# A change to a kernel

A Trainium2 kernel in raw Bass. Each change is traced through the code before it is run; then its result is given, and at the end why.

## The inputs

From the reference program:

~~~python
kernel_name = 'mk_seq_postln_d2_jaxref_r8_7d7fbb'
~~~

The reference program's inputs, by name, type and shape:

~~~text
L0_attn_x: float32 [4, 512, 256]
L0_attn_q_kernel: float32 [256, 256]
L0_attn_k_kernel: float32 [256, 64]
L0_attn_v_kernel: float32 [256, 64]
L0_attn_out_kernel: float32 [256, 256]
L0_ffn_router_w: float32 [8, 256]
L0_ffn_gate_up_proj: float32 [8, 256, 1024]
L0_ffn_down_proj: float32 [8, 512, 256]
L0_ffn_shared_gate_w: float32 [256, 512]
L0_ffn_shared_up_w: float32 [256, 512]
L0_ffn_shared_down_w: float32 [512, 256]
L1_attn_W_qkv: float32 [768, 256]
L1_attn_b_qkv: float32 [768]
L1_attn_W_out: float32 [256, 256]
L1_attn_b_out: float32 [256]
L1_ffn_w_up_q: int32 [1024, 256]
L1_ffn_w_up_scale: float32 [1024, 4]
L1_ffn_b_up: float32 [1024]
L1_ffn_w_up_lora_a: float32 [256, 16]
L1_ffn_w_up_lora_b: float32 [16, 1024]
L1_ffn_w_down_q: int32 [256, 1024]
L1_ffn_w_down_scale: float32 [256, 16]
L1_ffn_b_down: float32 [256]
L1_ffn_w_down_lora_a: float32 [1024, 16]
L1_ffn_w_down_lora_b: float32 [16, 256]
~~~

## The kernel

This version passes the check below. Parts that the changes do not touch are left out, as marked.

~~~python
from contextlib import ExitStack
import numpy as np
import concourse.bass as bass
from concourse import mybir
F32 = mybir.dt.float32
BF16 = mybir.dt.bfloat16
I32 = mybir.dt.int32
U32 = mybir.dt.uint32
ALU = mybir.AluOpType
ACT = mybir.ActivationFunctionType
AX = mybir.AxisListType
P = 128
B = 4
S = 512
C = 256
NC_ = C // P
NT = S // P
TT = B * NT
NH = 16
HD = C // NH
KV0 = 4
QK0 = C + KV0 * HD
QKV0 = C + 2 * KV0 * HD
E = 8
FE = 512
NF = FE // P
MT = TT + E - 1
HID = 1024
NK = HID // P
RANK = 16
BLOCK = 64
HG = NH // 4
STACK = 6 * HD
UNITS = 3
WIDE = 4
OPENING = ("max", 0)
LN_EPS = 1e-5
RMS_EPS = 1e-6
NEG = -1e30
MAXES = [(qt, h, 4 // (qt + 1) if qt < 2 else 1) for half in range(2) for qt in range(NT)
         for h in range(NH // 2 * half, NH // 2 * (half + 1), 4 // (qt + 1) if qt < 2 else 1)]
A_START = """X0 X1 Q0 Q1 Q2 Q3 rp0 rp1 +X0 +X1 V0 T0 rp2 T1 T2 +Q0 +Q1 +Q2 +Q3 +rp0 +rp1 +rp2"""
A_FIRST = """.rw0 | | | | | +T0 .F0 | >X0 | +T1 | +T2 | .F1 | >X1 | | | .F2 | | |"""
A_SECOND = """-F3 .V0 +Q0 | -P0 | -P1 +Q1 | +Q2 | +Q3 | .F0 +rp0 +rp1 +rp2 | -N0 -N1 | -R0 -Sg0 | -Sg1
-Sg2 -Sg3 | +T0 -Su0 .F1 | +T1 +T2 | -Su1 -Su2 | -Su3 | .F2 | -D0 | -D1 |"""
A_THIRD = """-F3 .V0 +X0 +X1 | +Q0 -P0 | -P1 | +Q1 | +Q2 | .F0 +Q3 +rp0 +rp1 +rp2 | -N0 -N1 | | -Sg0
-Sg1 -R0 -Sg2 -Sg3 | -Su0 .F1 | +T0 | +T1 +T2 -Su1 | -Su2 | -Su3 .F2 | -D0 | -D1 |"""
A_LAST = """.V0 -F3 | | -P0 | -P1 | | .F0 | -N0 | -N1 | -R0 | .F1 | | | | .F2 | | |"""
A_END = """-F3 =Sg0 =Sg1 -P0 -P1 =Sg2 =Sg3 =Su0 -N0 -N1 =Su1 -R0 =Su2 RK0 =Su3 rs0 =D0 -Sg0 =D1 ID0 re0 -Sg1 -Su0 -Su1"""
C_START = """Wb0 Wat0 Wat1 Wat2 *Sg2 *Sg3 *Su2 *Su3 Wq0 Wq1 Wq2 Wo0 cL0 cL1 cE0 *D0 *D1 cX0 cX1 +cL0 +cL1 cQ0 cQ1 cK0 cQ2
cK1 cQ3 cK2 cV0 cK3 cV1 +cE0 Wu0 Wu1 Wu2 Wu3 +cX0 +cX1 +cQ0 +cK0 m m m m +cQ1 +cK1 m m m m m m +cQ2 +cK2 m m m m m m
+cQ3 +cK3 m m m m m m m m m m m m m m m m m m Wd0 m m Wd1 m m Wd2 m m Wd3 m m m m cm0 +cV0 cM0 +cV1"""
C_FIRST = """Wul0 Wdl0 +m +m | Wul1 Wdl1 +m +m +m | Wul2 Wdl2 +m +m +m | Wul3 Wdl3 +m +m +m | .cF0 +m +m | +m +m +m +m | +m +m +m +m
| +m +m +m +m | .cF1 +m +m | +m +m +m +m | +m +m +m +m | +m +m +m +m +m | .cF2 +m +m +m +m | +cm0 +cM0 | >cL0 | >cL1 >cE0 |"""
C_SECOND = """-cF3 +cX0 | -cP0 +cX1 +cQ0 | +cK0 -cP1 +cQ1 | +cK1 +cQ2 | .cF0 +cQ3 +cK2 =cO0 +cK3 | +cV0 +cV1 =cO1
| -cN0 -cN1 -cH0 -cH1 >cL0 | -cH2 -cH3 >cL1 >cE0 +m +m +m +m -cH4 +m +m | .cF1 -cH5 +m +m -cH6 +m +m +m
-cH7 +m | +m +m +m | +m +m +m -cD0 +m +m +m | +m +m -cD1 +m +m +m +m | .cF2 +m +m +m -cD2 +m +m | +m
+m +m +m +m +m +m +m +m +m +m +m | +cm0 +cM0 -cD3 |  |"""
C_THIRD = """-cF3 +cX0 | -cP0 +cX1 +cQ0 | +cK0 -cP1 +cQ1 | +cK1 +cQ2 | .cF0 +cQ3 +cK2 =cO0 +cK3 | +cV0 +cV1 =cO1
| -cN0 -cN1 -cH0 -cH1 | -cH2 -cH3 +m +m +m +m -cH4 +m +m | .cF1 -cH5 +m +m +m -cH6 +m +m +m +m | +m
-cH7 | +m +m +m +m -cD0 +m +m +m | +m +m -cD1 +m +m +m | .cF2 +m +m -cD2 +m +m +m | +m +m +m +m +m
+m +m +m +m +m +m +m +m | +cm0 +cM0 -cD3 |  |"""
C_LAST = """-cF3 | -cP0 | -cP1 | =cO0 | .cF0 =cO1 -cN0 -cN1 | -cH0 -cH1 | -cH2 | -cH3 | .cF1 -cH4 | -cH5 |  |
-cH6 | .cF2 -cH7 | -cD0 | -cD1 | -cO0 |"""
C_END = """-cF3 =cD2 -cP0 -cP1 =cD3 -cN0 -cI0 -cI1 -cI2 -cI3 -cI4 -cN1 -cI5 -cI6 -cI7 =cO1 -cI8 -cI9
-cI10 -cI11 -cD0 -cI12 -cI13 -cD1 -cI14 -cI15 -cO0 -cD2 -cD3 -cO1"""
DVE_ONLY = ("rp", "rs", "re", "V", "F", "cF", "cK", "cL", "cE", "cm", "cO")
def expand(names, b, m):
    steps = []
    for x in names.split():
        sign = x[0] if x[0] in "=-.+>*" else ""
        to = b + {"=": -2, "-": -1, ".": 0, "+": 1, ">": 2, "*": B - 1}[sign] if sign else 0
        x = x[len(sign):]
        if x == "m":
            if to < B:
                steps.append(("max", to, m[0]))
            m[0] += 1
        elif 0 <= to < B:
            kind = x.rstrip("0123456789")
            steps.append((kind, to, int(x[len(kind):])))
    return steps
def attention_order(fills, name):
    steps = []
    last = B * NT * HG - 1
    for b, fill in enumerate(fills):
        m = [0]
        *fill, rest = fill.split("|")
        assert len(fill) == NT * HG and not rest.strip()
        for i, names in enumerate(fill):
            k = b * NT * HG + i
            if k == 0:
                steps.append((name + "S", b, i))
            if k < last:
                steps.append((name + "S", (k + 1) // (NT * HG), (k + 1) % (NT * HG)))
            steps += expand(names, b, m)
            steps.append((name + "P", b, i))
        assert m[0] in (0, len(MAXES)), m
    return steps
def a_order():
    return (expand(A_START, 0, [0]) + attention_order([A_FIRST, A_SECOND, A_THIRD, A_LAST], "att")
            + expand(A_END, B, [0]))
def c_order():
    return (expand(C_START, 0, [0]) + attention_order([C_FIRST, C_SECOND, C_THIRD, C_LAST], "catt")
            + expand(C_END, B, [0]))
def post_ln_layers(nc, ins, out):
    a_steps, c_steps = a_order(), c_order()
    shared = [s for s in a_steps + c_steps if "att" not in s[0] and s[0] not in DVE_ONLY and s[:2] != OPENING]
    unit_no = {s: n for n, s in enumerate(shared)}
    with ExitStack() as ctx:
        words = (nc.sbuf_bytes_remaining() if callable(nc.sbuf_bytes_remaining) else nc.sbuf_bytes_remaining) // 32 * 8 - 8
        arena = ctx.enter_context(nc.sbuf_tensor("arena", [P, words], F32))
        ps = ctx.enter_context(nc.psum_tensor("ps", [P, 8, 512], F32))
        top = [0]
# ... lines 114 to 129 left out
        identb = place([P], BF16)
# ... lines 131 to 138 left out
        x_sb = place([TT, C])
# ... lines 140 to 163 left out
        xs = place([NT, C])
# ... lines 165 to 179 left out
        score = place([NT])
        score_e = place([NT])
# ... lines 182 to 250 left out
        cq_stack = place([2, NH, S], BF16)
# ... lines 252 to 268 left out
        mneg = place([NT, NH])
        mparts = place([NT, 2, NH], BF16)
        m_t = place([S], BF16)
# ... lines 272 to 285 left out
        qscr = nc.dram_tensor("q_stacks_dram", [B, 2, 6, P, S], BF16).ap()
        kscr = nc.dram_tensor("k_stack_dram", [B, 6, KV0 * HD, S], BF16).ap()
        cscr = nc.dram_tensor("stacks_dram", [B, 2, 2, 6, P, S], BF16).ap()
        xs_dram = nc.dram_tensor("xs_dram", [TT * P, C], F32).ap()
        yg_dram = nc.dram_tensor("yg_dram", [MT * P, C], F32).ap()
        def sem(name):
            return ctx.enter_context(nc.semaphore(name))
# ... lines 293 to 350 left out
        m_parts = sem("max_parts_ready")
        s_m = sem("max_rows_loaded")
# ... lines 353 to 357 left out
        v_ones = sem("layer1_v_ones_ready")
        max_full = [sem(f"first_maxima_full{i}") for i in range(WIDE)]
        max_free = [sem(f"first_maxima_free{i}") for i in range(WIDE)]
        o_bias = sem("output_bias_added")
        score_ready = sem("last_scores_ready")
        zeroed = sem("low_rank_rows_zeroed")
        def yrow_of(b):
            return c_a_t.rearrange("p c (h n) -> p (c h) n", n=C) if b == 1 else yrow
        def h_of(b, f):
            if b < B - 1:
                return h_t[:, f, :]
            return h_last[:, f, :] if f < NF // 2 else hid_t[:, f - NF // 2, :]
        def qk_columns(i):
            return slice(C, QK0) if i == 0 else slice(P * (i - 1), P * i)
        def qk_width(i):
            return KV0 * HD if i == 0 else P
        def bank(step):
            return ps[:, 8 - UNITS + unit_no[step] % UNITS, :]
        def take(pe, step):
            if step[:2] == OPENING:
                if step[2] >= WIDE:
                    pe.wait_ge(max_free[step[2] % WIDE], step[2] // WIDE)
                return ps[:, step[2] % WIDE, :]
            u = unit_no[step]
            if u >= UNITS:
                pe.wait_ge(unit_free[u % UNITS], u // UNITS)
            return ps[:, 8 - UNITS + u % UNITS, :]
        def filled(eng, step):
            if step[:2] == OPENING:
                eng.wait_ge(max_full[step[2] % WIDE], step[2] // WIDE + 1)
                return ps[:, step[2] % WIDE, :]
            u = unit_no[step]
            eng.wait_ge(unit_full[u % UNITS], u // UNITS + 1)
            return ps[:, 8 - UNITS + u % UNITS, :]
        def consumed(eng, step):
            if step[:2] == OPENING:
                eng.wait_ge(max_free[step[2] % WIDE], step[2] // WIDE + 1)
                return
            u = unit_no[step]
            eng.wait_ge(unit_free[u % UNITS], u // UNITS + 1)
        def full_of(step):
            if step[:2] == OPENING:
                return max_full[step[2] % WIDE]
            return unit_full[unit_no[step] % UNITS]
        def free_of(step):
            if step[:2] == OPENING:
                return max_free[step[2] % WIDE]
            return unit_free[unit_no[step] % UNITS]
        block = ctx.enter_context(nc.Block())
        head0, headc = NT * HG, NT * HG
        @block.sync
        def _(sp):
            x_rows = ins["x"].rearrange("b (t p) c -> b p t c", p=P)
            sp.dma_start(ident, ins["ident"]).then_inc(s_ident, 16)
            sp.dma_start(x_sb[:, 0:NT, :], x_rows[0]).then_inc(s_x[0], 16)
            sp.dma_start(w_qkv[:, :, 0:C], ins["q_kernel"].rearrange("(c p) n -> p c n", p=P)).then_inc(s_w0, 16)
            sp.dma_start(w_qkv[:, :, C:QK0], ins["k_kernel"].rearrange("(c p) n -> p c n", p=P)).then_inc(s_w0, 16)
# ... lines 415 to 421 left out
            for b in range(1, B):
                sp.dma_start(x_sb[:, NT * b:NT * b + NT, :], x_rows[b]).then_inc(s_x[b], 16)
            sp.dma_start(s_gate, ins["shared_gate_w"].rearrange("(c p) n -> p c n", p=P)).then_inc(s_w1, 16)
            sp.dma_start(s_up, ins["shared_up_w"].rearrange("(c p) n -> p c n", p=P)).then_inc(s_w1, 16)
            sp.dma_start(s_down, ins["shared_down_w"].rearrange("(c p) n -> p c n", p=P)).then_inc(s_w1, 16)
            def layer0_parts(b, i):
                w = qk_width(i)
                for j in range(3):
                    if i == 0:
                        dst, src = kscr[b], parts[0:w, 0, 0:3 - j, :]
                    else:
                        dst, src = qscr[b, i - 1], parts[0:w, i % 2, j:j + 1, :].to_broadcast([w, 3 - j, S])
                    sp.dma_start(dst[(0, 3, 5)[j]:(3, 5, 6)[j]].rearrange("r p n -> p r n"), src).then_inc(s_scr[i % 2], 16)
# ... lines 435 to 452 left out
            def gate_up_load(experts):
                for e in experts:
                    sp.dma_start(gu[:, e, :, :], ins["gate_up_proj"][e].rearrange("(c p) n -> p c n", p=P))\
                      .then_inc(s_gu, 16)
            def xs_store(b):
                sp.wait_ge(xs_ready, b + 1)
                sp.dma_start(xs_dram[S * b:S * (b + 1), :].rearrange("(t p) c -> p t c", p=P), xs).then_inc(s_xs, 16)
# ... lines 460 to 492 left out
            def y_store(j, half):
                sp.wait_ge(y_sb, j + 1)
                sp.dma_start(yg_dram[bass.ds(j * P, P), :], yg[:, half, :]).then_inc(y_st[half], 16)
# ... lines 496 to 502 left out
            for dst, src in ((bv_b, ins["b_qkv"][2 * C:3 * C]), (bo_b, ins["b_out"]), (bd_b, ins["b_down"])):
                sp.dma_start(dst, src.rearrange("(a n) -> a n", a=1).to_broadcast([P, C])).then_inc(s_bias, 16)
            sp.dma_start(k_one_rows, ins["bf16_ones"]).then_inc(kones, 16)
            for step in c_steps:
                n, b, i = step
                if n == "cK":
# ... lines 509 to 518 left out
                    if of_k:
                        if b >= 2 and half == 0:
                            sp.wait_ge(pv_done, head0 * B + headc * (b - 1))
                        for t, dst in ((0, cq_stack), (1, ck_stack)):
                            sp.wait_ge(cs_scr[t], 48 * (2 * b + half + 1))
                            sp.dma_start(dst[0:STACK, b % 2, NH // 2 * half:NH // 2 * (half + 1), :],
                                         cscr[b, t, half].rearrange("r (d h) n -> (r d) h n", d=HD))\
                              .then_inc(cs_stack[half][b % 2], 16)
                elif n == "cM":
                    consumed(sp, step)
                    for j in range(2):
                        sp.dma_start(cq_stack[STACK + j:STACK + j + 1, b % 2, :, :], m_t[NH * j:NH * (j + 1), :])\
                          .then_inc(s_m, 16)
                elif n == "cO":
                    sp.wait_ge(y_ready, 2 * b + i + 1)
                    sp.dma_start(out.rearrange("b (t p) c -> b p t c", p=P)[b][:, 2 * i:2 * i + 2, :],
                                 y2[:, 2 * i:2 * i + 2, :]).then_inc(s_out, 16)
            sp.wait_ge(s_out, 32 * B)
        @block.tensor
        def _(pe):
            def transposes(step, pieces):
                dst = take(pe, step)
                for col, src, idn, rows in pieces:
                    n = src.shape[0]
                    last = nc.tensor.transpose(dst[0:rows, col:col + n], src, idn)
                last.then_inc(full_of(step), 1)
            def products(step, groups):
                dst = take(pe, step)
                for (rows, lo, hi), pairs in groups:
                    for n, (a, w) in enumerate(pairs):
                        last = nc.tensor.matmul(dst[0:rows, lo:hi], a, w, start=(n == 0), stop=(n == len(pairs) - 1))
                last.then_inc(full_of(step), 1)
            def cols(t):
                return slice(P * t, P * (t + 1))
            def shared_expert(step):
                n, b, i = step
                if n == "D":
                    for f in range(NF):
                        consumed(pe, ("Su", b, f))
                    products(step, [((P, C * t, C * (t + 1)), [(h_of(b, f)[:, cols(2 * i + t)], s_down[:, f, :])
                                                              for f in range(NF)]) for t in range(2)])
                else:
                    pe.wait_ge(s_w1, 48)
                    w = s_gate if n == "Sg" else s_up
                    products(step, [((P, 0, S), [(w[:, c, cols(i)], x1_of[b][:, c, :]) for c in range(2)])])
            def xg_turn(j, half, n, i):
                pe.wait_ge(xg_in[half], 16 * (i + 1))
                if n:
                    pe.wait_ge(xgt_sb, j)
                for c in range(2):
                    last = nc.tensor.transpose(ps[:, 4, cols(c)], xg[:, half, cols(c)], ident)
                last.then_inc(xgt_ps, 1)
# ... lines 571 to 646 left out
            def gate_or_up(j, half, n, up, e):
                if not up:
                    pe.wait_ge(xgt_sb, j + 1)
                    if n >= 2:
                        pe.wait_ge(h_done, j - 1)
                for c in range(2):
                    last = nc.tensor.matmul(ps[:, 2 * half + up, :], xg_t[:, half, c, :],
                                            gu[:, e, c, FE * up:FE * (up + 1)], start=(c == 0), stop=(c == 1))
                last.then_inc(u_full if up else g_full, 1)
            def h_turn(j, half, n):
                pe.wait_ge(h_done, j + 1)
                if n:
                    pe.wait_ge(ht_sb, j)
                for f in range(NF):
                    last = nc.tensor.transpose(ps[:, 5, cols(f)], hh[:, half, cols(f)], ident)
                last.then_inc(ht_ps, 1)
            def down(j, half, n, e):
                pe.wait_ge(ht_sb, j + 1)
                if n >= 2:
                    pe.wait_ge(y_sb, j - 1)
                for f in range(NF):
                    last = nc.tensor.matmul(ps[:, 6 + half, 0:C], hh_t[:, half, f, :], dn[:, e, f, :],
                                            start=(f == 0), stop=(f == NF - 1))
                last.then_inc(y_full, 1)
            def expert(j):
                return pe.value_load(ej_i[0:1, bass.ds(j, 1)], min_val=0, max_val=E - 1)
# ... lines 673 to 679 left out
            def tile_body(j, half, n, i, last=0):
                if last < 2:
                    e1 = expert(j + 1)
                    gate_or_up(j + 1, 1 - half, n + 1, 0, e1)
                h_turn(j, half, n)
                if last < 1:
                    xg_turn(j + 2, half, n + 2, i)
                if last < 2:
                    gate_or_up(j + 1, 1 - half, n + 1, 1, e1)
                down(j, half, n, expert(j))
# ... lines 690 to 699 left out
            for step in c_steps:
# ... lines 701 to 745 left out
                elif n == "max":
                    qt, h0, nh = MAXES[i]
                    if i % (len(MAXES) // 2) == 0:
                        pe.wait_ge(cs_stack[h0 // (NH // 2)][b % 2], 32 * (b // 2 + 1))
                    dst = take(pe, step)
                    w = P * (qt + 1)
                    for g in range(nh):
                        nc.tensor.matmul(dst[:, w * g:w * (g + 1)], cq_stack[0:STACK, b % 2, h0 + g, cols(qt)],
                                         ck_stack[0:STACK, b % 2, h0 + g, 0:w], start=True, stop=True)
                        last = nc.tensor.matmul(dst[:, w * g + P * qt:w * (g + 1)], identb, negmask,
                                                start=False, stop=True, skip_group_check=True)
                    last.then_inc(full_of(step), 1)
                elif n == "cM":
                    pe.wait_ge(m_parts, b + 1)
                    dst = take(pe, step).bitcast(BF16)
                    for t in range(NT):
                        last = nc.tensor.transpose(dst[0:2 * NH, cols(t)], mparts[:, t, :, :].rearrange("p a h -> p (a h)"),
                                                   identb)
                    last.then_inc(full_of(step), 1)
                elif n == "cattS":
                    hg, kt = i // NT, i % NT
                    k = head0 * B + headc * b + i
                    if i == 0:
                        pe.wait_ge(s_m, 32 * (b + 1))
                        pe.wait_ge(kones, 16)
                        pe.wait_ge(v_ones, 1)
                    for g in range(4):
                        h = 4 * hg + g
                        if g % 2 == 0:
                            pe.wait_ge(exp_done[g // 2], k)
# ... lines 776 to 779 left out
                elif n == "cattP":
# ... lines 781 to 784 left out
                    if kt == 0:
                        pe.wait_ge(o_evac, HG * (B + b) + hg)
                    pe.wait_ge(masked, headc * b + i + 1)
                    for g in range(4):
                        last = nc.tensor.matmul(ps[32 * g:32 * g + 32, 4, P * kt:S],
# ... lines 790 to 811 left out
        def _(act):
# ... lines 813 to 856 left out
            def silu_tile(j, half, n):
                act.wait_ge(g_full, j + 1)
                if n >= 2:
                    act.wait_ge(h_done, j - 1)
                nc.scalar.activation(sg[:, half, :], ps[:, 2 * half, :], ACT.Silu).then_inc(sg_ready, 1)
            def ht_tile(j, half, n):
                act.wait_ge(ht_ps, j + 1)
                if n >= 2:
                    act.wait_ge(y_full, j - 1)
                nc.scalar.activation(hh_t[:, half, :, :].rearrange("p f n -> p (f n)"), ps[:, 5, :], copy)\
                  .then_inc(ht_sb, 1)
# ... lines 868 to 878 left out
            for step in c_steps:
# ... lines 880 to 899 left out
                elif n in ("cX", "cN"):
                    dst = {"cX": c_x_t, "cN": c_x3_t}[n]
                    src = filled(act, step).rearrange("p (t c n) -> p t c n", t=2, c=2)
                    nc.scalar.activation(dst[:, :, 2 * P * i:2 * P * (i + 1)].rearrange("p c (t n) -> p t c n", t=2),
                                         src, copy).then_inc(free_of(step), 1)
                elif n == "cQ":
                    src = filled(act, step)
# ... lines 907 to 912 left out
                    for dst in (qf[i % 2], cparts[:, i % 2, 0, :]):
                        w = 2 * (i % 2) + i // 2
                        last = nc.scalar.activation(dst, src, ACT.Identity, bias=b_qk[:, w:w + 1],
                                                    scale=1.0 if i % 2 else 0.25)
                    last.then_inc(free_of(step), 1)
                elif n == "cattS":
                    kt = i % NT
                    if headc * b + i >= 2:
                        act.wait_ge(pv_done, head0 * B + headc * b + i - 1)
                    for p in range(2):
                        act.wait_ge(s_full[p], head0 * B + headc * b + i + 1)
                        nc.scalar.activation(cprobs[:, i % 2, 2 * p:2 * p + 2, P * kt:S], ps[:, 2 * p:2 * p + 2, P * kt:S],
                                             ACT.Exp).then_inc(exp_done[p], 1)
                elif n == "cM":
                    src = filled(act, step).bitcast(BF16)
                    if b:
                        act.wait_ge(s_m, 32 * b)
                    nc.scalar.activation(m_t[0:2 * NH, :], src[0:2 * NH, 0:S], copy).then_inc(free_of(step), 1)
                elif n == "cI":
                    half, k = i // NK, i % NK
                    nc.scalar.activation(hid_t[:, k, C * half:C * half + C], filled(act, step)[:, 0:C], ACT.Relu,
                                         bias=b_up[:, k:k + 1]).then_inc(free_of(step), 1)
                elif n == "cH":
                    nc.scalar.activation(hid_t[:, i, :], filled(act, step), ACT.Relu, bias=b_up[:, i:i + 1])\
                      .then_inc(free_of(step), 1)
        @block.vector
        def _(v):
            done = [0]
            def link(ins_):
                done[0] += 1
                ins_.then_inc(dve, 1)
                v.wait_ge(dve, done[0])
            def tick(ins_):
                done[0] += 1
                ins_.then_inc(dve, 1)
            def settle():
                v.wait_ge(dve, done[0])
            def rsqrt(x, y, t):
                link(nc.vector.tensor_scalar(y.bitcast(I32), x.bitcast(I32), -0.5, float(0x5F3759DF), ALU.mult, ALU.add))
                for _ in range(3):
                    link(nc.vector.tensor_tensor(t, y, y, ALU.mult))
                    link(nc.vector.scalar_tensor_tensor(out=t, in0=t, scalar=-0.5, in1=x, op0=ALU.mult, op1=ALU.mult))
                    link(nc.vector.scalar_tensor_tensor(out=y, in0=t, scalar=1.5, in1=y, op0=ALU.add, op1=ALU.mult))
            def stats(i, rows):
                for t in range(2):
                    tick(nc.vector.bn_stats(st[:, 2 * i + t, :], rows[:, t, :]))
# ... lines 959 to 985 left out
            def norm_step(b, i, dst, rows, done_sem, halves):
                stats(i, rows[:, 2 * i:2 * i + 2, :])
                if halves:
                    normalise(dst[:, 2 * i:2 * i + 2, :], rows[:, 2 * i:2 * i + 2, :], 2 * i, 2 * i + 2, done_sem, 2 * b + i + 1)
                elif i:
                    normalise(dst, rows, 0, NT, done_sem, 2 * b + 2)
            def rows_of(hg, turned, rows_t, norm, r, ready, n):
                by_q = turned.rearrange("p (k r) -> p k r", r=2 * HD)
                link(nc.vector.reciprocal(r, by_q[:, :, HD]))
                half = norm.rearrange("p (k r) -> p k r", r=2 * HD)[:, :, HD * (hg % 2):HD * (hg % 2 + 1)]
                link(nc.vector.tensor_tensor(half, by_q[:, :, 0:HD], r.unsqueeze(2).to_broadcast([P, S // (2 * HD), HD]),
                                             ALU.mult))
                if hg % 2:
                    nc.vector.transpose(rows_t[:, hg // 2, :], norm).then_inc(ready, 1)
                    v.wait_ge(ready, n + hg // 2 + 1)
            def shared_expert(step):
                n, b, i = step
                src = filled(v, step)
                if n == "Su":
                    consumed(v, ("Sg", b, i))
                    nc.vector.tensor_tensor(h_of(b, i), src, h_of(b, i), ALU.mult).then_inc(free_of(step), 1)
                else:
                    rows = x_sb[:, NT * b + 2 * i:NT * b + 2 * i + 2, :]
                    v.wait_ge(xs_ready, b + 1)
                    nc.vector.tensor_tensor(rows, src.rearrange("p (t n) -> p t n", t=2), rows, ALU.add)\
                        .then_inc(free_of(step), 1)
            def xgt_tile(j, half, n):
                v.wait_ge(xgt_ps, j + 1)
                if n >= 2:
                    v.wait_ge(u_full, j - 1)
                nc.vector.tensor_copy(xg_t[:, half, :, :].rearrange("p c n -> p (c n)"), ps[:, 4, 0:C]).then_inc(xgt_sb, 1)
# ... lines 1017 to 1023 left out
            for step in a_steps:
# ... lines 1025 to 1076 left out
                elif n == "P":
                    tiles = x_sb[:, NT * b:NT * b + NT, :]
                    rows = tiles[:, 2 * i:2 * i + 2, :]
                    src = filled(v, step).rearrange("p (t n) -> p t n", t=2)
                    nc.vector.tensor_tensor(rows, src, rows, ALU.add).then_inc(free_of(step), 1)
                    consumed(v, step)
                    norm_step(b, i, tiles, tiles, x1_ready, False)
                elif n == "R":
                    src = filled(v, step)[:, 0:NT * E].rearrange("p (t e) -> p t e", e=E)
                    nc.vector.tensor_copy(logits, src).then_inc(free_of(step), 1)
                    consumed(v, step)
                    for t in range(NT):
# ... lines 1089 to 1096 left out
                    settle()
                    link(nc.vector.tensor_copy(idxf, idx8[:, :, 0:1]))
                    nc.vector.tensor_tensor(onehot[:, NT * b:NT * b + NT, :], iotae.unsqueeze(1).to_broadcast([P, NT, E]),
                                            idxf.to_broadcast([P, NT, E]), ALU.is_equal).then_inc(topped, 1)
                    v.wait_ge(exp_sc, b + 1)
                    link(nc.vector.tensor_scalar(score, score_e, 1.0, None, ALU.add))
                    link(nc.vector.reciprocal(score, score))
                    rows = slice(NT * b, NT * b + NT)
                    if b == B - 1:
                        scored = nc.vector.tensor_copy(score_e, score)
                        scored.then_inc(score_ready, 1)
                        continue
                    if b:
                        v.wait_ge(s_xs, 16 * b)
                    nc.vector.tensor_tensor(xs, x_sb[:, rows, :], score.unsqueeze(2).to_broadcast([P, NT, C]),
                                            ALU.mult).then_inc(xs_ready, 1)
                elif n in ("Su", "D"):
                    if step == ("Su", B - 1, 1):
                        xgt_tile(0, 0, 0)
                    shared_expert(step)
                elif n == "RK":
                    src = filled(v, step)
                    flat = "p t e -> p (t e)"
                    tick(nc.vector.tensor_copy(rank.rearrange(flat), src[:, 0:P]))
                    nc.vector.tensor_copy(cnt_a.rearrange(flat), src[:, P:2 * P]).then_inc(free_of(step), 1)
                    consumed(v, step)
                    settle()
# ... lines 1124 to 1175 left out
            def h_tile(j, half, n):
                v.wait_ge(sg_ready, j + 1)
                v.wait_ge(u_full, j + 1)
                if n >= 2:
                    v.wait_ge(ht_ps, j - 1)
                nc.vector.tensor_tensor(hh[:, half, :], ps[:, 2 * half + 1, :], sg[:, half, :], ALU.mult).then_inc(h_done, 1)
            def y_tile(j, half, n, i):
                v.wait_ge(y_full, j + 1)
                if n >= 2:
                    v.wait_ge(y_st[half], 16 * i)
                nc.vector.tensor_copy(yg[:, half, :], ps[:, 6 + half, 0:C]).then_inc(y_sb, 1)
# ... lines 1187 to 1205 left out
            for step in c_steps:
# ... lines 1207 to 1249 left out
                elif n == "cV":
                    if b == 0 and i == 0:
                        v.wait_ge(s_bias, 48)
                    if b >= 2:
                        v.wait_ge(pv_done, head0 * B + headc * (b - 1))
                    src = filled(v, step).rearrange("p (t h d) -> p t h d", t=2, d=HD)
                    for t in range(2):
                        last = nc.vector.tensor_tensor(cv_aug[:, b % 2, 2 * i + t, :, 0:HD], src[:, t, :, :],
                                                       bv_b.rearrange("p (h d) -> p h d", d=HD), ALU.add)
                        if t == 0:
                            tick(last)
                    last.then_inc(free_of(step), 1)
                    if b == 0:
                        continue
                    consumed(v, ("cX", b, i))
                    rows = x_sb[:, NT * b + 2 * i:NT * b + 2 * i + 2, :]
                    link(nc.vector.tensor_tensor(rows, rows, bo_b.unsqueeze(1).to_broadcast([P, 2, C]), ALU.add))
                elif n == "max":
                    qt, h0, nh = MAXES[i]
                    w = P * (qt + 1)
                    if i == 0 and b:
                        v.wait_ge(m_parts, b)
                    nc.vector.tensor_reduce(mneg[:, qt, h0:h0 + nh],
                                            filled(v, step)[:, 0:nh * w].rearrange("p (h n) -> p h n", n=w),
                                            AX.X, ALU.max, negate=True).then_inc(free_of(step), 1)
                elif n == "cm":
                    for i in range(len(MAXES) - (UNITS if b else WIDE), len(MAXES)):
                        consumed(v, ("max", b, i))
                    link(nc.vector.tensor_copy(mparts[:, :, 0, :], mneg))
                    nc.vector.tensor_tensor(mparts[:, :, 1, :], mneg, mparts[:, :, 0, :], ALU.subtract).then_inc(m_parts, 1)
                elif n == "cF":
                    v.wait_ge(pv_done, head0 * B + headc * b + NT * (i + 1))
                    nc.vector.transpose(co_sb[:, i, :], ps[:, 4, :]).then_inc(o_evac, 1)
                    v.wait_ge(o_evac, HG * (B + b) + i + 1)
                    rows_of(i, co_sb[:, i, :], c_a_t, cattn, rden, cat_ready, 2 * b)
                elif n == "cP":
# ... lines 1286 to 1289 left out
                    src = filled(v, step).rearrange("p (t n) -> p t n", t=2)
                    nc.vector.tensor_tensor(rows, src, rows, ALU.add).then_inc(free_of(step), 1)
                    consumed(v, step)
                    norm_step(b, i, tiles, tiles, x3_ready, b == B - 1)
# ... lines 1294 to 1298 left out
                elif n == "cD":
                    row = x_sb[:, NT * b + i, :]
                    nc.vector.tensor_tensor(row, filled(v, step)[:, 0:C], row, ALU.add).then_inc(free_of(step), 1)
                    consumed(v, step)
                elif n == "cO":
                    if b and i == 0:
                        v.wait_ge(s_out, 32 * b)
                    norm_step(b, i, y2, x_sb[:, NT * b:NT * b + NT, :], y_ready, b >= B - 2)
        @block.gpsimd
        def _(pool):
            pool.wait_ge(score_ready, 1)
            pool.wait_ge(s_xs, 16 * (B - 1))
            nc.gpsimd.tensor_tensor(xs, x_sb[:, NT * (B - 1):NT * B, :], score_e.unsqueeze(2).to_broadcast([P, NT, C]),
                                    ALU.mult).then_inc(xs_ready, 1)
            consumed(pool, ("ID", 0, 0))
            pool.wait_ge(s_xs, 16 * B)
            for j in range(MT):
                if j == 2:
                    consumed(pool, ("D", B - 2, 0))
                    consumed(pool, ("D", B - 2, 1))
                    nc.gpsimd.memset(low_rank, 0.0).then_inc(zeroed, 1)
                if j >= 2:
                    pool.wait_ge(xgt_ps, j - 1)
# ... lines 1322 to 1324 left out
            pool.wait_ge(s_nat, 16 * 10)
            nc.gpsimd.tensor_scalar(n_up, n_up.bitcast(I32), 7.5, None, ALU.subtract).then_inc(poolc, 1)
            pool.wait_ge(poolc, 1)
            up4 = n_up.rearrange("p r (k j) -> p (r k) j", j=BLOCK)
            nc.gpsimd.tensor_tensor(up4, up4, n_ups.rearrange("p r k -> p (r k)").unsqueeze(2)
                                    .to_broadcast([P, NK * C // BLOCK, BLOCK]), ALU.mult).then_inc(deq, 1)
            pool.wait_ge(deq, 1)
            nc.gpsimd.tensor_scalar(n_dn, n_dn.bitcast(I32), 7.5, None, ALU.subtract).then_inc(poolc, 1)
            pool.wait_ge(poolc, 2)
            dn4 = n_dn.rearrange("p r (k j) -> p (r k) j", j=BLOCK)
            nc.gpsimd.tensor_tensor(dn4, dn4, n_dns.rearrange("p r k -> p (r k)").unsqueeze(2)
                                    .to_broadcast([P, 2 * HID // BLOCK, BLOCK]), ALU.mult).then_inc(deq, 1)
            pool.wait_ge(deq, 2)
            pool.wait_ge(y_st[0], 16 * (MT // 2 + 1))
            pool.wait_ge(y_st[1], 16 * (MT // 2))
            pool.wait_ge(y_full, MT)
            def gather(b):
                for t in range(NT):
                    nc.gpsimd.indirect_dma_start(out=yrow_of(b)[:, t, :], out_offset=None, in_=yg_dram,
                                                 in_offset=bass.IndirectOffsetOnAxis(ap=slot_i[:, NT * b + t:NT * b + t + 1],
                                                                                     axis=0)).then_inc(gathered[b % 2], 16)
# ... lines 1346 to 1375 left out
_NAMES = {
# ... lines 1377 to 1385 left out
def shape_constants():
# ... lines 1387 to 1393 left out
    def tiled(a):
        return np.ascontiguousarray(a.reshape(NT, P, HD).transpose(1, 0, 2))
    i = np.arange(P)
    return {
        "bf16_ones": np.full((2, NH * S), 0x3F803F80, np.uint32).view(f),
        "ident": np.eye(P, dtype=f), "upper": (i[:, None] < i[None, :]).astype(f), "cos": tiled(cos), "sin": tiled(sin),
        "iotap": np.tile(np.arange(P, dtype=f), (P, 1)), "iotae": np.tile(np.arange(E, dtype=f), (P, 1)), "tok_id": np.ascontiguousarray(np.arange(TT * P, dtype=f).reshape(TT, P).T), "iotaj": np.tile(np.arange(24, dtype=f), (P, 1)),
    }
def build(nc, arrays):
    args = {n: nc.dram_tensor(f"in_{n}", a.shape, mybir.dt.from_np(a.dtype), kind="ExternalInput").ap()
            for n, a in arrays.items()}
    out = nc.dram_tensor("out_0", (B, S, C), F32, kind="ExternalOutput").ap()
    post_ln_layers(nc, args, out)
# ... lines 1407 to 1428 left out
~~~

## The check

Each version is built for the chip and then run in the instruction-level simulator with its race detector on. The run must end, and the outputs must be finite and agree with the reference within bounds. A version can fail by a data race, a semaphore race, a deadlock, NaN or inf, wrong values, a read of memory that it has not written, or a refusal by the build. The simulator fills memory that was never written with NaN and refuses most reads of bytes that still belong to an earlier tile. The race detector takes semaphore waits and drains, with what follows from them, as order. Queue order serves between TensorE's matmuls and transposes, except in the row-tile case below; on another engine it does not order a compute instruction's write after an earlier compute instruction's read, whatever the distance. It also counts as data races, when nothing orders them, two engines on one PSUM bank and 32-partition quadrant, reads included; two matmuls from different row tiles of one tiling mode into one bank and quadrant; and two Pool instructions in which different Q7 cores both read or both write the same 16 partitions, the cores being counted from each operand's start partition. A wait on an engine's compute instruction covers its earlier compute instructions. Most reads of SBUF or PSUM bytes last written under another tensor's name are refused, padding included.

## Change 1, to the kernel above

~~~diff
--- before.py
+++ after.py
@@ -33,7 +33,6 @@
 STACK = 6 * HD
 UNITS = 3
 WIDE = 4
-OPENING = ("max", 0)
 LN_EPS = 1e-5
 RMS_EPS = 1e-6
 NEG = -1e30
@@ -48,10 +47,11 @@
 A_LAST = """.V0 -F3 | | -P0 | -P1 | | .F0 | -N0 | -N1 | -R0 | .F1 | | | | .F2 | | |"""
 A_END = """-F3 =Sg0 =Sg1 -P0 -P1 =Sg2 =Sg3 =Su0 -N0 -N1 =Su1 -R0 =Su2 RK0 =Su3 rs0 =D0 -Sg0 =D1 ID0 re0 -Sg1 -Su0 -Su1"""
 C_START = """Wb0 Wat0 Wat1 Wat2 *Sg2 *Sg3 *Su2 *Su3 Wq0 Wq1 Wq2 Wo0 cL0 cL1 cE0 *D0 *D1 cX0 cX1 +cL0 +cL1 cQ0 cQ1 cK0 cQ2
-cK1 cQ3 cK2 cV0 cK3 cV1 +cE0 Wu0 Wu1 Wu2 Wu3 +cX0 +cX1 +cQ0 +cK0 m m m m +cQ1 +cK1 m m m m m m +cQ2 +cK2 m m m m m m
-+cQ3 +cK3 m m m m m m m m m m m m m m m m m m Wd0 m m Wd1 m m Wd2 m m Wd3 m m m m cm0 +cV0 cM0 +cV1"""
-C_FIRST = """Wul0 Wdl0 +m +m | Wul1 Wdl1 +m +m +m | Wul2 Wdl2 +m +m +m | Wul3 Wdl3 +m +m +m | .cF0 +m +m | +m +m +m +m | +m +m +m +m
-| +m +m +m +m | .cF1 +m +m | +m +m +m +m | +m +m +m +m | +m +m +m +m +m | .cF2 +m +m +m +m | +cm0 +cM0 | >cL0 | >cL1 >cE0 |"""
+cK1 cQ3 cK2 cV0 cK3 cV1 +cE0 Wu0 Wu1 Wu2 Wu3 +cX0 +cX1 +cQ0 +cK0 m m m m m m +cQ1 +cK1 m m m m m m m
++cQ2 +cK2 m m m m m m m m m cm0 Wd0 Wd1 Wd2 Wd3 cM0 +cV0 +cV1"""
+C_FIRST = """Wul0 .m .m .m .m | Wul1 .m .m .m .m +cQ3 +cK3 | Wul2 .m .m .m .m | Wul3 .m .m .m .m | .cF0 .m .m | .m .m .m .m | .cm1 .cM1 Wdl0 Wdl1 +m +m +m
+| Wdl2 Wdl3 +m +m +m +m | .cF1 +m +m +m +m +m | +m +m +m +m +m +m | +m +m +m +m +m +m +m | +m +m +m +m +m +m +m | .cF2 +m +m +m +m +m
+| +m +m +m +m +m +m +m | +cm0 +cM0 >cL0 | >cL1 >cE0 |"""
 C_SECOND = """-cF3 +cX0 | -cP0 +cX1 +cQ0 | +cK0 -cP1 +cQ1 | +cK1 +cQ2 | .cF0 +cQ3 +cK2 =cO0 +cK3 | +cV0 +cV1 =cO1
 | -cN0 -cN1 -cH0 -cH1 >cL0 | -cH2 -cH3 >cL1 >cE0 +m +m +m +m -cH4 +m +m | .cF1 -cH5 +m +m -cH6 +m +m +m
 -cH7 +m | +m +m +m | +m +m +m -cD0 +m +m +m | +m +m -cD1 +m +m +m +m | .cF2 +m +m +m -cD2 +m +m | +m
@@ -65,6 +65,8 @@
 C_END = """-cF3 =cD2 -cP0 -cP1 =cD3 -cN0 -cI0 -cI1 -cI2 -cI3 -cI4 -cN1 -cI5 -cI6 -cI7 =cO1 -cI8 -cI9
 -cI10 -cI11 -cD0 -cI12 -cI13 -cD1 -cI14 -cI15 -cO0 -cD2 -cD3 -cO1"""
 DVE_ONLY = ("rp", "rs", "re", "V", "F", "cF", "cK", "cL", "cE", "cm", "cO")
+def opening(step):
+    return step[:2] == ("max", 0) and step[2] < len(MAXES) // 2
 def expand(names, b, m):
     steps = []
     for x in names.split():
@@ -73,17 +75,16 @@
         x = x[len(sign):]
         if x == "m":
             if to < B:
-                steps.append(("max", to, m[0]))
-            m[0] += 1
+                steps.append(("max", to, m[to]))
+                m[to] += 1
         elif 0 <= to < B:
             kind = x.rstrip("0123456789")
             steps.append((kind, to, int(x[len(kind):])))
     return steps
-def attention_order(fills, name):
+def attention_order(fills, name, m):
     steps = []
     last = B * NT * HG - 1
     for b, fill in enumerate(fills):
-        m = [0]
         *fill, rest = fill.split("|")
         assert len(fill) == NT * HG and not rest.strip()
         for i, names in enumerate(fill):
@@ -94,17 +95,20 @@
                 steps.append((name + "S", (k + 1) // (NT * HG), (k + 1) % (NT * HG)))
             steps += expand(names, b, m)
             steps.append((name + "P", b, i))
-        assert m[0] in (0, len(MAXES)), m
     return steps
 def a_order():
-    return (expand(A_START, 0, [0]) + attention_order([A_FIRST, A_SECOND, A_THIRD, A_LAST], "att")
-            + expand(A_END, B, [0]))
+    m = [0] * B
+    return (expand(A_START, 0, m) + attention_order([A_FIRST, A_SECOND, A_THIRD, A_LAST], "att", m)
+            + expand(A_END, B, m))
 def c_order():
-    return (expand(C_START, 0, [0]) + attention_order([C_FIRST, C_SECOND, C_THIRD, C_LAST], "catt")
-            + expand(C_END, B, [0]))
+    m = [0] * B
+    steps = (expand(C_START, 0, m) + attention_order([C_FIRST, C_SECOND, C_THIRD, C_LAST], "catt", m)
+             + expand(C_END, B, m))
+    assert m == [len(MAXES)] * B, m
+    return steps
 def post_ln_layers(nc, ins, out):
     a_steps, c_steps = a_order(), c_order()
-    shared = [s for s in a_steps + c_steps if "att" not in s[0] and s[0] not in DVE_ONLY and s[:2] != OPENING]
+    shared = [s for s in a_steps + c_steps if "att" not in s[0] and s[0] not in DVE_ONLY and not opening(s)]
     unit_no = {s: n for n, s in enumerate(shared)}
     with ExitStack() as ctx:
         words = (nc.sbuf_bytes_remaining() if callable(nc.sbuf_bytes_remaining) else nc.sbuf_bytes_remaining) // 32 * 8 - 8
@@ -361,6 +365,13 @@
         o_bias = sem("output_bias_added")
         score_ready = sem("last_scores_ready")
         zeroed = sem("low_rank_rows_zeroed")
+        def m_heads(b, i):
+            return slice(0, NH) if b else slice(NH // 2 * i, NH // 2 * (i + 1))
+        def parts_of_m(b, i):
+            if b:
+                return 2 * NH, mparts
+            by_half = mparts.rearrange("p t a h -> p (t a h)").rearrange("p (t u a h) -> p t u a h", t=NT, u=2, a=2)
+            return NH, by_half[:, :, i, :, :]
         def yrow_of(b):
             return c_a_t.rearrange("p c (h n) -> p (c h) n", n=C) if b == 1 else yrow
         def h_of(b, f):
@@ -374,7 +385,7 @@
         def bank(step):
             return ps[:, 8 - UNITS + unit_no[step] % UNITS, :]
         def take(pe, step):
-            if step[:2] == OPENING:
+            if opening(step):
                 if step[2] >= WIDE:
                     pe.wait_ge(max_free[step[2] % WIDE], step[2] // WIDE)
                 return ps[:, step[2] % WIDE, :]
@@ -383,24 +394,24 @@
                 pe.wait_ge(unit_free[u % UNITS], u // UNITS)
             return ps[:, 8 - UNITS + u % UNITS, :]
         def filled(eng, step):
-            if step[:2] == OPENING:
+            if opening(step):
                 eng.wait_ge(max_full[step[2] % WIDE], step[2] // WIDE + 1)
                 return ps[:, step[2] % WIDE, :]
             u = unit_no[step]
             eng.wait_ge(unit_full[u % UNITS], u // UNITS + 1)
             return ps[:, 8 - UNITS + u % UNITS, :]
         def consumed(eng, step):
-            if step[:2] == OPENING:
+            if opening(step):
                 eng.wait_ge(max_free[step[2] % WIDE], step[2] // WIDE + 1)
                 return
             u = unit_no[step]
             eng.wait_ge(unit_free[u % UNITS], u // UNITS + 1)
         def full_of(step):
-            if step[:2] == OPENING:
+            if opening(step):
                 return max_full[step[2] % WIDE]
             return unit_full[unit_no[step] % UNITS]
         def free_of(step):
-            if step[:2] == OPENING:
+            if opening(step):
                 return max_free[step[2] % WIDE]
             return unit_free[unit_no[step] % UNITS]
         block = ctx.enter_context(nc.Block())
@@ -526,9 +537,10 @@
                               .then_inc(cs_stack[half][b % 2], 16)
                 elif n == "cM":
                     consumed(sp, step)
+                    rows, _ = parts_of_m(b, i)
                     for j in range(2):
-                        sp.dma_start(cq_stack[STACK + j:STACK + j + 1, b % 2, :, :], m_t[NH * j:NH * (j + 1), :])\
-                          .then_inc(s_m, 16)
+                        sp.dma_start(cq_stack[STACK + j:STACK + j + 1, b % 2, m_heads(b, i), :],
+                                     m_t[rows // 2 * j:rows // 2 * (j + 1), :]).then_inc(s_m, 16)
                 elif n == "cO":
                     sp.wait_ge(y_ready, 2 * b + i + 1)
                     sp.dma_start(out.rearrange("b (t p) c -> b p t c", p=P)[b][:, 2 * i:2 * i + 2, :],
@@ -756,17 +768,20 @@
                                                 start=False, stop=True, skip_group_check=True)
                     last.then_inc(full_of(step), 1)
                 elif n == "cM":
-                    pe.wait_ge(m_parts, b + 1)
+                    pe.wait_ge(m_parts, b + 2 if b else i + 1)
                     dst = take(pe, step).bitcast(BF16)
+                    rows, of_m = parts_of_m(b, i)
                     for t in range(NT):
-                        last = nc.tensor.transpose(dst[0:2 * NH, cols(t)], mparts[:, t, :, :].rearrange("p a h -> p (a h)"),
+                        last = nc.tensor.transpose(dst[0:rows, cols(t)], of_m[:, t, :, :].rearrange("p a h -> p (a h)"),
                                                    identb)
                     last.then_inc(full_of(step), 1)
                 elif n == "cattS":
                     hg, kt = i // NT, i % NT
                     k = head0 * B + headc * b + i
+                    if i == headc // 2 and b == 0:
+                        pe.wait_ge(s_m, 64)
                     if i == 0:
-                        pe.wait_ge(s_m, 32 * (b + 1))
+                        pe.wait_ge(s_m, 32 * (b + 2) if b else 32)
                         pe.wait_ge(kones, 16)
                         pe.wait_ge(v_ones, 1)
                     for g in range(4):
@@ -925,9 +940,10 @@
                                              ACT.Exp).then_inc(exp_done[p], 1)
                 elif n == "cM":
                     src = filled(act, step).bitcast(BF16)
-                    if b:
-                        act.wait_ge(s_m, 32 * b)
-                    nc.scalar.activation(m_t[0:2 * NH, :], src[0:2 * NH, 0:S], copy).then_inc(free_of(step), 1)
+                    if b or i:
+                        act.wait_ge(s_m, 32 * (b + 1) if b else 32)
+                    rows, _ = parts_of_m(b, i)
+                    nc.scalar.activation(m_t[0:rows, :], src[0:rows, 0:S], copy).then_inc(free_of(step), 1)
                 elif n == "cI":
                     half, k = i // NK, i % NK
                     nc.scalar.activation(hid_t[:, k, C * half:C * half + C], filled(act, step)[:, 0:C], ACT.Relu,
@@ -1100,12 +1116,11 @@
                                             idxf.to_broadcast([P, NT, E]), ALU.is_equal).then_inc(topped, 1)
                     v.wait_ge(exp_sc, b + 1)
                     link(nc.vector.tensor_scalar(score, score_e, 1.0, None, ALU.add))
+                    if b == B - 1:
+                        nc.vector.reciprocal(score, score).then_inc(score_ready, 1)
+                        continue
                     link(nc.vector.reciprocal(score, score))
                     rows = slice(NT * b, NT * b + NT)
-                    if b == B - 1:
-                        scored = nc.vector.tensor_copy(score_e, score)
-                        scored.then_inc(score_ready, 1)
-                        continue
                     if b:
                         v.wait_ge(s_xs, 16 * b)
                     nc.vector.tensor_tensor(xs, x_sb[:, rows, :], score.unsqueeze(2).to_broadcast([P, NT, C]),
@@ -1268,15 +1283,18 @@
                     qt, h0, nh = MAXES[i]
                     w = P * (qt + 1)
                     if i == 0 and b:
-                        v.wait_ge(m_parts, b)
+                        v.wait_ge(m_parts, b + 1)
                     nc.vector.tensor_reduce(mneg[:, qt, h0:h0 + nh],
                                             filled(v, step)[:, 0:nh * w].rearrange("p (h n) -> p h n", n=w),
                                             AX.X, ALU.max, negate=True).then_inc(free_of(step), 1)
                 elif n == "cm":
-                    for i in range(len(MAXES) - (UNITS if b else WIDE), len(MAXES)):
-                        consumed(v, ("max", b, i))
-                    link(nc.vector.tensor_copy(mparts[:, :, 0, :], mneg))
-                    nc.vector.tensor_tensor(mparts[:, :, 1, :], mneg, mparts[:, :, 0, :], ALU.subtract).then_inc(m_parts, 1)
+                    first = b == 0 and i == 0
+                    upto, banks = (len(MAXES) // 2, WIDE) if first else (len(MAXES), UNITS)
+                    for u in range(upto - banks, upto):
+                        consumed(v, ("max", b, u))
+                    heads, (_, of_m) = m_heads(b, i), parts_of_m(b, i)
+                    link(nc.vector.tensor_copy(of_m[:, :, 0, :], mneg[:, :, heads]))
+                    nc.vector.tensor_tensor(of_m[:, :, 1, :], mneg[:, :, heads], of_m[:, :, 0, :], ALU.subtract).then_inc(m_parts, 1)
                 elif n == "cF":
                     v.wait_ge(pv_done, head0 * B + headc * b + NT * (i + 1))
                     nc.vector.transpose(co_sb[:, i, :], ps[:, 4, :]).then_inc(o_evac, 1)
@@ -1308,7 +1326,7 @@
         def _(pool):
             pool.wait_ge(score_ready, 1)
             pool.wait_ge(s_xs, 16 * (B - 1))
-            nc.gpsimd.tensor_tensor(xs, x_sb[:, NT * (B - 1):NT * B, :], score_e.unsqueeze(2).to_broadcast([P, NT, C]),
+            nc.gpsimd.tensor_tensor(xs, x_sb[:, NT * (B - 1):NT * B, :], score.unsqueeze(2).to_broadcast([P, NT, C]),
                                     ALU.mult).then_inc(xs_ready, 1)
             consumed(pool, ("ID", 0, 0))
             pool.wait_ge(s_xs, 16 * B)
~~~

### Trace

1. Hunks in order.
- Constants: `OPENING` is removed.
- `C_START` and `C_FIRST` are rewritten. Batch 0's second half of maxima moves into attention, where new steps `cm1` and `cM1` follow it; `+cQ3 +cK3` move too. The `Wd` and `Wdl` steps shift.
- `opening(step)` now covers only maxima 0..21 of batch 0, in banks 0..3 with `max_full`/`max_free`. Maxima 22..43 join `shared`, in banks 5..7.
- `m` becomes a list with one counter per batch, and the assertion moves to `c_order`.
- `m_heads` and `parts_of_m` give half views of `mparts`.
- SP, PE, ACT and DVE `cM`/`cm`/`cattS` code gets new shapes and new `s_m` and `m_parts` values.
- Last router step: the copy to `score_e` goes, and Pool reads `score`.

2. Does the assertion `m == [len(MAXES)] * B` hold? `MAXES` has 2+4+8+8 = 22 per half, 44 in all. `C_START` holds 6+7+9 = 22. `C_FIRST` has `.m` 4,4,4,4,2,4 = 22, so batch 0 reaches 44. Its `+m` are 3,4,5,6,7,7,5,7 = 44 for batch 1. `C_SECOND` and `C_THIRD` are unchanged, and each passed the old test for 44. `C_LAST` and `C_END` have none. Slots of `C_FIRST`: `.cF1` is at slot 8, `.cF2` at 12, `+cm0` at 14, `>cL1` at 15, then an empty rest. That is 16 slots.

3. Stack availability. Max 22 has h0 = 8, so `cs_stack[1][0]` must reach 32. Its load is issued by SP at batch 0's `cK3`, early in `C_START`. Batch 1's second half is loaded at `+cK3` in slot 1, and its max 22 comes no earlier than slot 9. The projection `+cQ3` reads `c_x_t` in slot 1. The next overwrite is `+cX0` of `C_SECOND`, where ACT waits for a PE transpose that follows on the same queue. The Trainium skill says matmuls start and complete in program order, so the write is after the read.

4. Opening banks. PE's `take` for maxima 4..21 waits `max_free[i%4] >= i//4`. Increments per residue are 6,6,5,5. `cm0` waits for u = 18..21: residue 2 at 5, residue 3 at 5, residue 0 at 6, residue 1 at 6. All are reachable and exact.

5. Can `cattS(0,0)` write banks 0..3 while DVE still reduces there? PE waits `s_m >= 32`. Those DMAs follow `consumed(sp, cM0)`, then ACT's copy, PE's transposes, `m_parts >= 1`, and `cm0`, which waited for all opening reductions. The chain closes it. Later maxima use banks 5..7 through `unit_full`/`unit_free`, so they never meet the attention banks.

6. `parts_of_m(0, i)`: 128 elements per partition are regrouped as t=4, u=2, a=2, h=8. Half i at tile t starts at 32t+16i, and `p a h -> p (a h)` is 16 contiguous elements. The transpose fills 16 rows: 0..7 high parts, 8..15 low parts. ACT copies `m_t[0:16, :]`, and SP sends rows 8j..8j+7 to `cq_stack[96+j, 0, 8i:8i+8, :]`. Each side holds 8x512 elements. For b >= 1 the view is the old one with 32 rows.

7. `s_m` values: batch 0 `cM0` gives 32, `cM1` 64, batch 1 96, batch 2 128, batch 3 160. ACT waits 32 before `cM1` and 32(b+1) = 64, 96, 128 afterwards, so no two groups of DMAs are in flight on one count. PE waits 32 at `cattS(0,0)`, 64 at i = 8, then 96, 128, 160. `i == headc // 2` is i = 8, where hg = 2 and heads 8..11 begin, the first of the second half.

8. Does the wait for 64 deadlock? `cattS(0,8)` is emitted at the head of slot 7, and `.cM1` in slot 6. `cM1` needs `m_parts >= 2`, from `cm1` in slot 6 after maxima 41..43, the last of which is in slot 5. DVE meets `.cF0` in slot 4, needing P(0,0)..P(0,3), all earlier. ACT meets `cattS(0,7)` before `cM1`, and PE issued that one first too. Each wait points backwards in the common order.

9. `m_parts`: 1, 2, then 3, 4, 5. PE waits i+1 for batch 0 and b+2 afterwards: 3, 4, 5. DVE's max 0 of batch 1 waits 2, which covers `cm1`'s reads of `mneg`. Values agree.

10. Does max 22 overwrite `mneg` under `cm0`'s subtract, on the same engine with no direct wait? It writes heads 8..11 against reads of 0..7, so bytes are disjoint. Beyond that, its `unit_full` wait comes from a PE instruction behind `cM0`, which waited `m_parts >= 1`. Ordered either way.

11. `mparts` rewriting: `cm1` writes the other half, and PE's `cM0` read precedes the maxima that DVE waited for. Batch 1's `cm0` covers everything, but waits for maxima PE ran after `cM1`. The in-place `link` separates the copy from the subtract.

12. DMA of `cM1` into rows 96..97, heads 8..15, runs while PE reads heads 0..7 for scores; maxima read only rows 0..95. The bytes are disjoint. Batch 2's `cM0` reuses this slot behind ACT's wait for 96 and PE work after all of batch 0's attention.

13. Scores: `link(tensor_scalar)` completes before the in-place `reciprocal`, which now raises `score_ready`. Pool waits for it and reads `score`, [P, NT] fp32 in SBUF, legal there. Printed DVE writes of `score` occur only in `R`, and b = 3 is the last. `done` counts itself, so dropping a `link` leaves no missing tick.

14. Weight steps: `Wd` stays before `Wdl`, and `Wul`/`Wdl` precede `-cH0` and `-cD0` of `C_SECOND`. Their bodies lie in omitted lines; no guess is made. `+cV0 +cV1` still precede batch 1's attention. The unit numbers up to the first `m` are unchanged, and the expert phase keeps its fixed banks.

15. Weighing: no fault was met. The riskiest new access is the second half's `m_t` and `cq_stack` rows written during attention. ACT's `s_m` wait at 32 and PE's `pe.wait_ge(s_m, 64)` at i = 8 close it. The forecast is a pass, with residual doubt on the omitted `Wdl` bodies.

Verdict before the run: it passes the check (chance of passing: 85 in 100).

### Result

The version passed the check. It also gave the right result on a Trainium2 chip.

## Why change 1 passed

A near version produced NaN or inf:

~~~text
NonfiniteError: ps has 14 nan elements, 0.068359375%
~~~

From that version to this one (the hunks that bear on the fault; 2 others are left out):

~~~diff
--- before.py
+++ after.py
@@ -368,4 +368,9 @@
         def m_heads(b, i):
             return slice(0, NH) if b else slice(NH // 2 * i, NH // 2 * (i + 1))
+        def parts_of_m(b, i):
+            if b:
+                return 2 * NH, mparts
+            by_half = mparts.rearrange("p t a h -> p (t a h)").rearrange("p (t u a h) -> p t u a h", t=NT, u=2, a=2)
+            return NH, by_half[:, :, i, :, :]
         def yrow_of(b):
             return c_a_t.rearrange("p c (h n) -> p (c h) n", n=C) if b == 1 else yrow
@@ -533,8 +538,8 @@
                 elif n == "cM":
                     consumed(sp, step)
-                    heads = m_heads(b, i)
+                    rows, _ = parts_of_m(b, i)
                     for j in range(2):
-                        sp.dma_start(cq_stack[STACK + j:STACK + j + 1, b % 2, heads, :],
-                                     m_t[2 * NH * j:2 * NH * j + heads.stop - heads.start, :]).then_inc(s_m, 16)
+                        sp.dma_start(cq_stack[STACK + j:STACK + j + 1, b % 2, m_heads(b, i), :],
+                                     m_t[rows // 2 * j:rows // 2 * (j + 1), :]).then_inc(s_m, 16)
                 elif n == "cO":
                     sp.wait_ge(y_ready, 2 * b + i + 1)
@@ -766,10 +771,8 @@
                     pe.wait_ge(m_parts, b + 2 if b else i + 1)
                     dst = take(pe, step).bitcast(BF16)
+                    rows, of_m = parts_of_m(b, i)
                     for t in range(NT):
-                        for a in range(2):
-                            heads = m_heads(b, i)
-                            at = 2 * NH * a
-                            last = nc.tensor.transpose(dst[at:at + heads.stop - heads.start, cols(t)],
-                                                       mparts[:, t, a, heads], identb)
+                        last = nc.tensor.transpose(dst[0:rows, cols(t)], of_m[:, t, :, :].rearrange("p a h -> p (a h)"),
+                                                   identb)
                     last.then_inc(full_of(step), 1)
                 elif n == "cattS":
@@ -940,6 +943,6 @@
                     if b or i:
                         act.wait_ge(s_m, 32 * (b + 1) if b else 32)
-                    n_m = m_heads(b, i).stop - m_heads(b, i).start
-                    nc.scalar.activation(m_t[0:2 * NH + n_m, :], src[0:2 * NH + n_m, 0:S], copy).then_inc(free_of(step), 1)
+                    rows, _ = parts_of_m(b, i)
+                    nc.scalar.activation(m_t[0:rows, :], src[0:rows, 0:S], copy).then_inc(free_of(step), 1)
                 elif n == "cI":
                     half, k = i // NK, i % NK
~~~

The easiest break was the row range that ACT copies out of PSUM for `cM`. In this version `parts_of_m` packs both parts of a half side by side. Each of the four transposes fills `dst[0:rows, cols(t)]` with rows = 16, and ACT reads `src[0:rows, 0:S]`. That is 16 rows by 512 bf16 columns, all freshly written. SP then takes rows 0..7 and 8..15.

The near version transposed each part alone, to rows 0..7 and, with `at = 2 * NH * a`, to rows 32..39. Its ACT still read `src[0:2 * NH + n_m, 0:S]`, 40 rows. Rows 8..31 held no output of this step. The message fits: 14 elements at 0.068359375% means 20480 elements, which is 40 x 512, so the read is a batch 0 `cM` (later batches would read 48 rows). Which of the two it was is not printed. Only 14 NaNs suggests older fp32 results in the bank whose halves, read as bf16, happen to be NaN; this is likely, not shown. The deciding rule here, that a NaN in the rows of `ps` that ACT's copy reads stops the run, comes from the message.

The near version's SP sent only rows 0..7 and 32..39, so by the code the stray rows reached no output. A chip run of it is not run; the failure looks like the checker's only.

The trace in hindsight. The forecast was right. Step 6 decided it: the transpose fills 16 rows, ACT copies `m_t[0:16, :]`, and SP sends two groups of 8. This is exactly where the near version failed, though step 15 ranked the `m_t` and `cq_stack` rows written during attention, closed by the `s_m` waits, as the riskiest access instead. Recounted: 22 + 22 + 44 maxima, 6,6,5,5 increments on `max_free`, and `s_m` at 32, 64, 96, 128, 160. Step 14 rested on left-out lines for the weight steps, and step 3 partly on the left-out `cK` lines. The result settles those doubts for this version in the simulator, and the separate chip run gave the right result.

To carry over. When transposes into a PSUM bank are split or repacked, compare the rows they write with the rows the evacuating copy reads: rows in a gap hold old fp32 bits that a bf16 view can read as NaN, even if nobody uses them later.
